# A change to a kernel

A Trainium2 kernel in raw Bass. Each change is traced through the code before it is run; then its result is given, and at the end why.

## The inputs

From the reference program:

~~~python
kernel_name = 'mk_dlrm_tower_d1_rec_r8_06a54d'
~~~

The reference program's inputs, by name, type and shape:

~~~text
r_dense_t: float32 [2048, 256]
ids: int32 [2048, 26]
tbl_0: float32 [1000, 64]
tbl_1: float32 [12500, 64]
tbl_2: float32 [125000, 64]
tbl_3: float32 [12500, 64]
tbl_4: float32 [12500, 64]
tbl_5: float32 [1250, 64]
tbl_6: float32 [12500, 64]
tbl_7: float32 [12500, 64]
tbl_8: float32 [1250, 64]
tbl_9: float32 [1000, 64]
tbl_10: float32 [1250, 64]
tbl_11: float32 [1250, 64]
tbl_12: float32 [12500, 64]
tbl_13: float32 [125000, 64]
tbl_14: float32 [12500, 64]
tbl_15: float32 [125000, 64]
tbl_16: float32 [1000, 64]
tbl_17: float32 [1000, 64]
tbl_18: float32 [12500, 64]
tbl_19: float32 [1250, 64]
tbl_20: float32 [1000, 64]
tbl_21: float32 [1250, 64]
tbl_22: float32 [1250, 64]
tbl_23: float32 [1000, 64]
tbl_24: float32 [1000, 64]
tbl_25: float32 [1250, 64]
W_top1: float32 [768, 512]
b_top1: float32 [512]
W_top2: float32 [512, 256]
b_top2: float32 [256]
W_top3: float32 [256, 1]
L0_rec_Wd: float32 [128, 256]
L0_rec_gd: float32 [128]
L0_rec_bd: float32 [128]
L0_rec_Ws: float32 [128, 64]
L0_rec_gs: float32 [128]
L0_rec_bs: float32 [128]
L0_rec_Wsi: float32 [32, 26]
L0_rec_gsi: float32 [32]
L0_rec_bsi: float32 [32]
L0_rec_Wl: float32 [512, 528]
L0_rec_gl: float32 [512]
L0_rec_bl: float32 [512]
~~~

## The kernel

This version passes the check below. Parts that the changes do not touch are left out, as marked.

~~~python
import numpy as np
import concourse.bass as bass
from concourse import mybir
from contextlib import ExitStack
F32 = mybir.dt.float32
AFFINE = ((range(0, 3), range(3, 10)), (range(10, 13), range(13, 20)), (range(20, 23), range(23, 30)), (range(30, 32), ()))
BF16 = mybir.dt.bfloat16
I32 = mybir.dt.int32
ACT = mybir.ActivationFunctionType
ALU = mybir.AluOpType
AX = mybir.AxisListType.X
N_SAMPLES, N_TABLES, D_EMB = 2048, 26, 64
D_DENSE, D_OUT, N_PROJ = 256, 128, 32
D_PAIR, D_USED = 512, 384
D_H1, D_H2 = 512, 256
P = 128
TILE = P
TILES = N_SAMPLES // TILE
GRP = 4
GROUPS = TILE // GRP
ROWS = GRP * N_TABLES
CHUNKS = 4
CG = GROUPS // CHUNKS
CP = CG // 2
QG = 4
QC = N_PROJ // QG
EPS = 1e-5
PARTS = 9
LAST_LAG = 6
STEPS = TILES + LAST_LAG
class Step:
    def __init__(self, k, u):
        self.k, self.u, self.fixed = k, u, isinstance(k, int)
    def live(self, lag):
        return not self.fixed or 0 <= 2 * self.k + self.u - lag < TILES
    def tile(self, lag):
        return self.k * 2 + (self.u - lag)
    def slot(self, lag):
        return (self.u - lag) % 2
    def visits(self, lag):
        return self.k + (self.u - lag) // 2
    def count(self, lag, per, more):
        return self.k * (2 * per) + ((self.u - lag) * per + more)
def wait(eng, sem, value):
    if not isinstance(value, int) or value > 0:
        eng.wait_ge(sem, value)
def run_steps(eng, step):
    first = LAST_LAG + LAST_LAG % 2
    for s in range(first):
        step(Step(s // 2, s % 2))
    with eng.Fori(first // 2, TILES // 2) as k:
        step(Step(k, 0))
        step(Step(k, 1))
    for s in range(TILES, STEPS):
        step(Step(s // 2, s % 2))
def build(nc, d, y_out):
    with ExitStack() as ctx:
        def sb(name, shape, dt=F32):
            return ctx.enter_context(nc.sbuf_tensor(name, shape, dt))
        def sem(name):
            return ctx.enter_context(nc.semaphore(name))
        def bank(name):
            return ctx.enter_context(nc.psum_tensor(name, [P, 512], F32))
        ident = sb("ident", [P, P])
# ... lines 65 to 90 left out
        wd = sb("wd", [P, 2, D_OUT])
# ... lines 92 to 94 left out
        w2 = sb("w2", [P, 4, D_H2])
        w3 = sb("w3", [P, 2])
        cols = sb("cols", [P, 14])
        b1, b2 = cols[:, 0:4], cols[:, 4:6]
        gl, bl = cols[:, 6:9], cols[:, 9:12]
        gd, bd = cols[:, 12:13], cols[:, 13:14]
        gsi_b = sb("gsi_b", [P, N_PROJ])
        bsi_b = sb("bsi_b", [P, N_PROJ])
        eps = sb("eps", [P, 1])
# ... lines 104 to 119 left out
        yn = [sb(f"yn{i}", [P, TILE, N_PROJ]) for i in range(2)]
        feat = [sb(f"feat{i}", [P, TILE, 1 + N_PROJ]) for i in range(2)]
        zc = [sb(f"zc{i}", [P, QG, GROUPS, QC]) for i in range(2)]
        zs = [sb(f"zs{i}", [P, GRP, GROUPS, QC]) for i in range(2)]
        dense_x = [sb(f"dense_x{i}", [P, 2, TILE]) for i in range(2)]
        dense_h = [sb(f"dense_h{i}", [P, 2, TILE]) for i in range(2)]
        x_raw = sb("x_raw", [P, D_OUT])
        x_junk = sb("x_junk", [P, D_OUT])
        x_stat = sb("x_stat", [P, 3])
        x_n = sb("x_n", [P, D_OUT])
        o_junk = sb("o_junk", [P, D_PAIR])
        o_stat = sb("o_stat", [P, 3])
        o_n = sb("o_n", [P, D_USED])
        h0 = sb("h0", [P, 3, TILE])
        h1 = sb("h1", [P, 4, TILE])
        h2 = sb("h2", [P, 2, TILE])
        y_all = sb("y_all", [P, TILES])
        pa, pw, pv = bank("pa"), bank("pw"), bank("pv")
        pt = [bank("pt0"), bank("pt1")]
        pz, po, ph = bank("pz"), bank("po"), bank("ph")
        early_loaded, late_loaded, ids_loaded = sem("early_loaded"), sem("late_loaded"), sem("ids_loaded")
        gathered = [[sem(f"gathered{i}_{c}") for c in range(CHUNKS)] for i in range(2)]
        dense_x_loaded = [sem(f"dense_x_loaded{i}") for i in range(2)]
# ... lines 143 to 145 left out
        rows_ready, idx_ready, chunk_open = sem("rows_ready"), sem("idx_ready"), sem("chunk_open")
        prep_pe, prep_dve = sem("prep_pe"), sem("prep_dve")
        emb_t_done, w_done, v_done, t_done = sem("emb_t_done"), sem("w_done"), sem("v_done"), sem("t_done")
        z_done, o_done, ot_done, x_done = sem("z_done"), sem("o_done"), sem("ot_done"), sem("x_done")
        h1_done, h2_done, xt_done, y_done = sem("h1_done"), sem("h2_done"), sem("xt_done"), sem("y_done")
        emb_t_ready, v_ready, sq_ready, affine_ready = sem("emb_t_ready"), sem("v_ready"), sem("sq_ready"), sem("affine_ready")
        q_sd_ready, y_sd_ready = sem("q_sd_ready"), sem("y_sd_ready")
        x_raw_ready, x_ss_ready, x_sd_ready, x_n_ready, x_ready = (
            sem("x_raw_ready"), sem("x_ss_ready"), sem("x_sd_ready"), sem("x_n_ready"), sem("x_ready"))
        o_ss_ready, o_sd_ready, o_n_ready = sem("o_ss_ready"), sem("o_sd_ready"), sem("o_n_ready")
        h0_ready, h1_ready, h2_ready, y_ready = sem("h0_ready"), sem("h1_ready"), sem("h2_ready"), sem("y_ready")
        prod_ready, q_ready, q_rstd_ready, emb_n_ready = sem("prod_ready"), sem("q_ready"), sem("q_rstd_ready"), sem("emb_n_ready")
        ss_ready, y_rstd_ready, yn_ready = sem("ss_ready"), sem("y_rstd_ready"), sem("yn_ready")
        zc_ready, x_rstd_ready, o_rstd_ready = sem("zc_ready"), sem("x_rstd_ready"), sem("o_rstd_ready")
        EARLY = 13
        LATE = 4
        N_PREP = 14
        block = ctx.enter_context(nc.Block())
        @block.sync
        def _(sp):
            sp.dma_start(ids[:], d["ids_t"][:, :]).then_inc(ids_loaded, 16)
            sp.dma_start(base[:], d["table_base"]).then_inc(ids_loaded, 16)
            for to, src in ((ident[:], d["ident"]), (centre[:], d["centre"]), (ws2[:, 0], d["Ws"]), (ws2[:, 1], d["Ws"]),
                            (gs_b[:], d["gs"].to_broadcast([P, D_OUT])), (wsi_raw[:], d["wsi_diag"]),
                            (wsi_mask[:], d["wsi_mask"]), (pick[:], d["pick"]),
                            (bs_b[:], d["bs"].to_broadcast([PARTS, D_OUT])), (cols[:], d["cols"]),
                            (gsi_b[:], d["gsi"].to_broadcast([P, N_PROJ])), (bsi_b[:], d["bsi"].to_broadcast([P, N_PROJ])),
                            (wd[:], d["wd_t"])):
                sp.dma_start(to, src).then_inc(early_loaded, 16)
            for to, src in ((wl[:], d["wl_sq"]), (w1[:], d["w1_k"]), (w2[:], d["w2_k"]), (w3[:], d["w3_k"])):
                sp.dma_start(to, src).then_inc(late_loaded, 16)
            def step(s):
                if s.live(1):
                    wait(sp, x_done, s.count(1, 1, -1))
                    sp.dma_start(dense_x[s.slot(1)][:], d["dense_t"][s.tile(1)]).then_inc(dense_x_loaded[s.slot(1)], 16)
                if s.live(4):
                    wait(sp, h1_done, s.count(4, 1, -1))
                    sp.dma_start(dense_h[s.slot(4)][:], d["dense_t"][s.tile(4)]).then_inc(dense_h_loaded[s.slot(4)], 16)
                if s.live(3):
                    wait(sp, zc_ready, s.count(3, 2, 2))
                    wait(sp, o_done, s.count(3, 1, -1))
                    for c in range(QG):
                        for j in range(GRP):
                            sp.dma_start(zs[s.slot(3)][32 * c:32 * c + 32, j], zc[s.slot(3)][32 * j:32 * j + 32, c]
                                         ).then_inc(zs_loaded[s.slot(3)], 16)
            run_steps(sp, step)
            sp.wait_ge(y_ready, TILES)
            sp.dma_start(y_out, y_all[:]).then_inc(out_stored, 16)
            sp.wait_ge(out_stored, 16)
        @block.gpsimd
        def _(pool):
            pool.wait_ge(ids_loaded, 32)
            nc.gpsimd.tensor_tensor(rows[:], ids[:], base[:].to_broadcast([ROWS, TILES * GROUPS]), ALU.add).then_inc(rows_ready, 1)
            pool.wait_ge(rows_ready, 1)
            def step(s):
                if not s.live(0):
                    return
                for c in range(CHUNKS):
                    wait(pool, gathered[s.slot(0)][c], s.visits(0) * (16 * CG))
                nc.gpsimd.tensor_copy(idx[s.slot(0)][:], rows[:, bass.ds(s.tile(0) * GROUPS, GROUPS)]).then_inc(idx_ready, 1)
                pool.wait_ge(idx_ready, s.count(0, 1, 1))
                for c in range(CHUNKS):
                    wait(pool, emb_n_ready, s.count(0, CHUNKS, c + 1 - 2 * CHUNKS))
                    pool.sem_inc(chunk_open)
                    for g in range(c * CG, (c + 1) * CG):
                        pool.indirect_dma_start(
                            emb[s.slot(0)][:, g], None, d["tables"],
                            bass.IndirectOffsetOnAxis(ap=idx[s.slot(0)][:, g:g + 1], axis=0),
                        ).then_inc(gathered[s.slot(0)][c], 16)
            run_steps(pool, step)
        @block.scalar
        def _(act):
            act.wait_ge(prep_dve, 1)
            def affine(s, projections):
                for p in projections if s.live(2) else ():
                    ins = nc.scalar.activation(feat[s.slot(2)][:, :, 1 + p], yn[s.slot(2)][:, :, p], ACT.Identity,
                                               bias=bsi_b[:, p:p + 1], scale=gsi_b[:, p:p + 1])
                    if p == N_PROJ - 1:
                        ins.then_inc(affine_ready, 1)
            def step(s):
                for c in range(CHUNKS):
                    if s.live(0):
                        wait(act, emb_t_done, s.count(0, CHUNKS, c + 1))
                        wait(act, w_done, s.count(0, CHUNKS, c + 1 - CHUNKS))
                        nc.scalar.copy(emb_t[:, c].rearrange("p a r -> p (a r)"), pa[:, 0:CP * ROWS]).then_inc(emb_t_ready, 1)
                    if s.live(1):
                        wait(act, v_done, s.count(1, CHUNKS, c + 1))
                        wait(act, t_done, s.count(1, 2 * CHUNKS, 2 * c + 2 - 2 * CHUNKS))
                        nc.scalar.copy(v[:, c], pv[:]).then_inc(v_ready, 1)
                    if s.live(1 if c == 0 else 0):
                        at, b = (1, CHUNKS - 1) if c == 0 else (0, c - 1)
                        wait(act, q_ready, s.count(at, CHUNKS, b + 1))
                        wait(act, q_rstd_ready, s.count(at, CHUNKS, b + 1 - CHUNKS))
                        nc.scalar.activation(q_sd[:, CG * b:CG * (b + 1)], q[:, CG * b:CG * (b + 1)], ACT.Sqrt, bias=eps[:ROWS]).then_inc(q_sd_ready, 1)
                    if s.live(2) and c == 0:
                        if s.fixed and s.tile(2) == 0:
                            act.wait_ge(early_loaded, 16 * EARLY)
                        wait(act, yn_ready, s.count(2, 2 * CHUNKS, 2 * CHUNKS))
                        wait(act, z_done, s.count(2, 2, -2))
                    affine(s, AFFINE[c][0])
                    if s.live(1):
                        for h in range(2):
                            n = 2 * c + h
                            wait(act, t_done, s.count(1, 2 * CHUNKS, n + 1))
                            wait(act, ss_ready, s.count(1, 2 * CHUNKS, n - 1))
                            nc.scalar.activation(sq[h][:].rearrange("p a b -> p (a b)"), pt[h][:], ACT.Square).then_inc(sq_ready, 1)
                    if s.live(2) and c == 2:
                        wait(act, x_rstd_ready, s.count(2, 1, 1))
                        wait(act, xt_done, s.count(2, 1, 0))
                        nc.scalar.activation(x_n[:], x_raw[:], ACT.Copy, scale=x_stat[:, 2:3]).then_inc(x_n_ready, 1)
                    affine(s, AFFINE[c][1])
                    if s.live(1):
                        wait(act, ss_ready, s.count(1, 2 * CHUNKS, 2 * c + 2))
                        wait(act, y_rstd_ready, s.count(1, CHUNKS, c + 1 - CHUNKS))
                        nc.scalar.activation(y_sd[:, c], ss[:, c], ACT.Sqrt, bias=eps[:], scale=1.0 / N_PROJ).then_inc(y_sd_ready, 1)
                    if c == 0:
                        if s.live(5):
                            wait(act, o_done, s.count(5, 1, 1))
                            wait(act, o_n_ready, s.count(5, 1, 0))
                            nc.scalar.activation(o_junk[:], po[:], ACT.Square, accum_out=o_stat[:, 0:1]).then_inc(o_ss_ready, 1)
                        if s.live(5):
                            wait(act, o_ss_ready, s.count(5, 1, 1))
                            nc.scalar.activation(o_stat[:, 1:2], o_stat[:, 0:1], ACT.Sqrt, bias=eps[:], scale=1.0 / D_PAIR).then_inc(o_sd_ready, 1)
                    if c == 1:
                        if s.live(2):
                            wait(act, x_raw_ready, s.count(2, 1, 1))
                            wait(act, x_rstd_ready, s.count(2, 1, 0))
                            nc.scalar.activation(x_junk[:], x_raw[:], ACT.Square, accum_out=x_stat[:, 0:1]).then_inc(x_ss_ready, 1)
                        if s.live(5):
                            wait(act, o_rstd_ready, s.count(5, 1, 1))
                            wait(act, ot_done, s.count(5, 1, 0))
                            nc.scalar.activation(o_n[:], po[:, 0:D_USED], ACT.Copy, scale=o_stat[:, 2:3]).then_inc(o_n_ready, 1)
                        if s.live(2):
                            wait(act, x_ss_ready, s.count(2, 1, 1))
                            nc.scalar.activation(x_stat[:, 1:2], x_stat[:, 0:1], ACT.Sqrt, bias=eps[:], scale=1.0 / D_OUT).then_inc(x_sd_ready, 1)
                    if c == 2:
                        if s.live(2):
                            wait(act, xt_done, s.count(2, 1, 1))
                        if s.live(5):
                            wait(act, ot_done, s.count(5, 1, 1))
                            for k in range(3):
                                last = nc.scalar.activation(h0[:, k], ph[:, P * k:P * (k + 1)], ACT.Identity,
                                                            bias=bl[:, k:k + 1], scale=gl[:, k:k + 1])
                            last.then_inc(h0_ready, 1)
                        if s.live(2):
                            nc.scalar.activation(feat[s.slot(2)][:].rearrange("p (g j) f -> p j g f", j=GRP)[:, :, :, 0],
                                                 ph[:, 384:512].rearrange("p (j g) -> p j g", j=GRP), ACT.Identity,
                                                 bias=bd, scale=gd).then_inc(x_ready, 1)
            run_steps(act, step)
        @block.vector
        def _(dve):
            links = [0]
            def link(ins):
                links[0] += 1
                ins.then_inc(prep_dve, 1)
                dve.wait_ge(prep_dve, links[0])
            nc.vector.memset(eps[:], EPS)
            nc.vector.memset(ones[:], 1.0)
# ... lines 304 to 324 left out
            for k in range(2):
                nc.vector.tensor_scalar(picked[:, k, 0], part_hi[:, k], pick[:, 3 * k:3 * k + 1], None, ALU.mult)
            dve.wait_ge(prep_dve, links[0])
            link(nc.vector.tensor_scalar(picked[:, 0, 2], part_lo[:, 0], pick[:, 2:3], None, ALU.mult))
            for k in range(2):
# ... lines 330 to 344 left out
            def step(s):
                for c in range(CHUNKS):
                    if s.live(1 if c == 0 else 0):
                        at, b = (1, CHUNKS - 1) if c == 0 else (0, c - 1)
                        g = slice(CG * b, CG * (b + 1))
                        wait(dve, q_sd_ready, s.count(at, CHUNKS, b + 1))
                        nc.vector.reciprocal(q_rstd[:, g], q_sd[:, g]).then_inc(q_rstd_ready, 1)
                        wait(dve, q_rstd_ready, s.count(at, CHUNKS, b + 1))
                        wait(dve, v_done, s.count(at, CHUNKS, b + 1 - CHUNKS))
                        nc.vector.tensor_tensor(emb_n[:, g], emb[s.slot(at)][:, g],
                                                q_rstd[:, g].unsqueeze(2).to_broadcast([ROWS, CG, D_EMB]),
                                                ALU.mult).then_inc(emb_n_ready, 1)
                    if s.live(3) and c % 2:
                        half = c // 2
                        wait(dve, z_done, s.count(3, 2, half + 1))
                        if half == 0:
                            wait(dve, zs_loaded[s.slot(3)], s.visits(3) * (16 * QG * GRP))
                        nc.vector.tensor_copy(zc[s.slot(3)][:, :, 16 * half:16 * (half + 1)],
                                              pz[:].rearrange("p (g c q) -> p c g q", c=QG, q=QC)).then_inc(zc_ready, 1)
                    if s.live(1):
                        for h in range(2):
                            wait(dve, sq_ready, s.count(1, 2 * CHUNKS, 2 * c + h + 1))
                            wait(dve, y_sd_ready, s.count(1, CHUNKS, c + 1 - CHUNKS))
                            nc.vector.reduce_sum(ss[:, c, h], sq[h][:], AX).then_inc(ss_ready, 1)
                    if s.live(0):
                        wait(dve, w_done, s.count(0, CHUNKS, c + 1))
                        nc.vector.tensor_tensor(prod[:], pw[0:ROWS].rearrange("p (a b) -> p a b", b=D_EMB),
                                                emb[s.slot(0)][:, CG * c:CG * (c + 1)], ALU.mult).then_inc(prod_ready, 1)
                    if s.live(1):
                        wait(dve, y_sd_ready, s.count(1, CHUNKS, c + 1))
                        nc.vector.reciprocal(y_rstd[:, c], y_sd[:, c]).then_inc(y_rstd_ready, 1)
                    if s.live(0):
                        wait(dve, prod_ready, s.count(0, CHUNKS, c + 1))
                        wait(dve, q_sd_ready, s.count(0, CHUNKS, c + 1 - CHUNKS))
                        nc.vector.reduce_sum(q[:, CG * c:CG * (c + 1)], prod[:], AX).then_inc(q_ready, 1)
                    if s.live(1):
# ... lines 381 to 383 left out
                        for h in range(2):
                            out = yn[s.slot(1)][:].rearrange("p (a h j) f -> p h a j f", h=2, j=GRP)[:, h, CP * c:CP * (c + 1)]
                            nc.vector.tensor_tensor(
                                out, pt[h][:].rearrange("p (a j f) -> p a j f", a=CP, j=GRP),
                                y_rstd[:, c, h].rearrange("p (a j) -> p a j", a=CP).unsqueeze(3).to_broadcast([P, CP, GRP, N_PROJ]),
                                ALU.mult).then_inc(yn_ready, 1)
                    if c == 0:
                        if s.live(2):
                            wait(dve, x_done, s.count(2, 1, 1))
                            if s.live(6):
                                wait(dve, h2_done, s.count(6, 1, 1))
                            wait(dve, x_n_ready, s.count(2, 1, 0))
                            nc.vector.tensor_copy(x_raw[:], ph[:, 384:512]).then_inc(x_raw_ready, 1)
                        if s.live(6):
                            wait(dve, h2_done, s.count(6, 1, 1))
                            for m in range(2):
                                last = nc.vector.tensor_scalar(h2[:, m], ph[:, P * m:P * (m + 1)], b2[:, m:m + 1], 0.0, ALU.add, ALU.max)
                            last.then_inc(h2_ready, 1)
                    if c == 1 and s.live(6):
                        wait(dve, y_done, s.count(6, 1, 1))
                        nc.vector.tensor_copy(y_all[:, bass.ds(s.tile(6), 1)], ph[:, 0:1]).then_inc(y_ready, 1)
                    if c == 3 and s.live(5):
                        wait(dve, h1_done, s.count(5, 1, 1))
                        for m in range(4):
                            last = nc.vector.tensor_scalar(h1[:, m], ph[:, P * m:P * (m + 1)], b1[:, m:m + 1], 0.0, ALU.add, ALU.max)
                        last.then_inc(h1_ready, 1)
                    if s.live(2) and c == 1:
                        wait(dve, x_sd_ready, s.count(2, 1, 1))
                        wait(dve, x_n_ready, s.count(2, 1, 0))
                        nc.vector.reciprocal(x_stat[:, 2:3], x_stat[:, 1:2]).then_inc(x_rstd_ready, 1)
                    if s.live(5) and c == 0:
                        wait(dve, o_sd_ready, s.count(5, 1, 1))
                        nc.vector.reciprocal(o_stat[:, 2:3], o_stat[:, 1:2]).then_inc(o_rstd_ready, 1)
            run_steps(dve, step)
        @block.tensor
        def _(pe):
            pe.wait_ge(early_loaded, 16 * EARLY)
            ws_flat = ws2[:].rearrange("p h d -> p (h d)")
            nc.tensor.matmul(pa[:, 0:P], centre[:], ws_flat, start=True, stop=True).then_inc(prep_pe, 1)
            nc.tensor.matmul(pw[:, 0:P], ws_flat, centre[:], start=True, stop=True).then_inc(prep_pe, 1)
            pe.wait_ge(prep_dve, 5)
            nc.tensor.matmul(pv[:, 0:D_EMB], wc2[:], wc2[:, 0:D_EMB], start=True, stop=True).then_inc(prep_pe, 1)
            nc.tensor.matmul(pz[0:PARTS, 0:P], ones[:], wsi[:], start=True, stop=True).then_inc(prep_pe, 1)
            def step(s):
                for c in range(CHUNKS):
                    if s.live(0):
                        pe.wait_ge(gathered[s.slot(0)][c], (s.visits(0) + 1) * (16 * CG))
                        wait(pe, emb_t_ready, s.count(0, CHUNKS, c))
                        if s.fixed and s.tile(0) == 0 and c == 0:
                            pe.wait_ge(prep_dve, N_PREP)
                        for a in range(CP):
                            g = CG * c + 2 * a
                            last = nc.tensor.transpose(pa[:, ROWS * a:ROWS * (a + 1)],
                                                       emb[s.slot(0)][:, g:g + 2].rearrange("p g d -> p (g d)"), ident[:ROWS, :ROWS])
                        last.then_inc(emb_t_done, 1)
                    if s.live(1):
                        wait(pe, emb_n_ready, s.count(1, CHUNKS, c + 1))
                        wait(pe, v_ready, s.count(1, CHUNKS, c))
                        for a in range(CP):
                            g = CG * c + 2 * a
                            last = nc.tensor.matmul(pv[:, P * a:P * (a + 1)], emb_n[:, g:g + 2].rearrange("p g d -> p (g d)"), wsi[:],
                                                    start=True, stop=True)
                        last.then_inc(v_done, 1)
                    if s.live(3):
                        if c == 0:
                            wait(pe, affine_ready, s.count(3, 1, 1))
                            wait(pe, x_ready, s.count(3, 1, 1))
                        if c % 2 == 0:
                            wait(pe, zc_ready, s.count(3, 2, c // 2))
                        for g in range(CG * c, CG * (c + 1)):
                            for j in range(GRP):
                                t = feat[s.slot(3)][:, GRP * g + j]
                                col = N_PROJ * (g % 16)
                                last = nc.tensor.matmul(pz[32 * j:32 * j + 32, col:col + N_PROJ], t[:, 1:1 + N_PROJ], t[:, 0:N_PROJ],
                                                        start=True, stop=True)
                        if c % 2:
                            last.then_inc(z_done, 1)
                    if s.live(1):
                        wait(pe, v_ready, s.count(1, CHUNKS, c + 1))
                        for h in range(2):
                            wait(pe, yn_ready, s.count(1, 2 * CHUNKS, 2 * c + h - 1))
                            hd = slice(D_EMB * h, D_EMB * (h + 1))
                            nc.tensor.matmul(pt[h][:], wg_t[hd, :], v[hd, c], start=True, stop=False)
                            nc.tensor.matmul(pt[h][:], bs_rows[:], s_rows[:].rearrange("r a b -> r (a b)"),
                                             start=False, stop=True).then_inc(t_done, 1)
                    if s.live(0):
                        wait(pe, emb_t_ready, s.count(0, CHUNKS, c + 1))
                        wait(pe, prod_ready, s.count(0, CHUNKS, c))
                        for a in range(CP):
                            last = nc.tensor.matmul(pw[0:ROWS, P * a:P * (a + 1)], emb_t[:, c, a], gram[:], start=True, stop=True)
                        last.then_inc(w_done, 1)
                    if s.live(4) and c >= 2:
                        if c == 2:
                            if s.fixed and s.tile(4) == 0:
                                pe.wait_ge(prep_dve, N_PREP + 3)
                            pe.wait_ge(zs_loaded[s.slot(4)], (s.visits(4) + 1) * (16 * QG * GRP))
                            wait(pe, o_n_ready, s.count(4, 1, 0))
                        for k in range(4 * (c - 2), 4 * (c - 2) + 4):
                            last = nc.tensor.matmul(po[:], zs[s.slot(4)][:].rearrange("p j g q -> p (j g) q")[:, :, k], wl[:, k],
                                                    start=(k == 0), stop=(k == QC - 1))
                        if c == 3:
                            last.then_inc(o_done, 1)
                    if c == 0:
                        if s.live(6):
                            wait(pe, h1_ready, s.count(6, 1, 1))
                            for m in range(2):
                                for k in range(4):
                                    last = nc.tensor.matmul(ph[:, P * m:P * (m + 1)], w2[:, k, P * m:P * (m + 1)], h1[:, k], start=(k == 0), stop=(k == 3))
                            last.then_inc(h2_done, 1)
                        if s.live(2):
                            if s.fixed and s.tile(2) == 0:
                                pe.wait_ge(prep_dve, N_PREP + 3)
                            pe.wait_ge(dense_x_loaded[s.slot(2)], (s.visits(2) + 1) * 16)
                            wait(pe, x_ready, s.count(2, 1, 0))
                            for k in range(2):
                                last = nc.tensor.matmul(ph[:, 384:512], dense_x[s.slot(2)][:, k], wd[:, k], start=(k == 0), stop=(k == 1))
                            last.then_inc(x_done, 1)
                    if c == 1 and s.live(6):
                        wait(pe, h2_ready, s.count(6, 1, 1))
                        wait(pe, x_raw_ready, s.count(2, 1, 1) if s.live(2) else 0)
                        for k in range(2):
                            last = nc.tensor.matmul(ph[:, 0:1], h2[:, k], w3[:, k:k + 1], start=(k == 0), stop=(k == 1))
                        last.then_inc(y_done, 1)
                    if c == 2:
                        wait(pe, y_ready, s.count(6, 1, 1) if s.live(6) else 0)
                        if s.live(5):
                            wait(pe, o_n_ready, s.count(5, 1, 1))
                            for k in range(3):
                                last = nc.tensor.transpose(ph[:, P * k:P * (k + 1)], o_n[:, P * k:P * (k + 1)], ident[:])
                            last.then_inc(ot_done, 1)
                        if s.live(2):
                            wait(pe, x_raw_ready, s.count(2, 1, 1))
                            wait(pe, x_n_ready, s.count(2, 1, 1))
                            nc.tensor.transpose(ph[:, 384:512], x_n[:], ident[:]).then_inc(xt_done, 1)
                    if c == 3 and s.live(5):
                        if s.fixed and s.tile(5) == 0:
                            pe.wait_ge(late_loaded, 16 * LATE)
                        wait(pe, h0_ready, s.count(5, 1, 1))
                        wait(pe, x_ready, s.count(2, 1, 1) if s.live(2) else 0)
                        pe.wait_ge(dense_h_loaded[s.slot(5)], (s.visits(5) + 1) * 16)
                        for m in range(4):
                            for k in range(5):
                                rhs = h0[:, k] if k < 3 else dense_h[s.slot(5)][:, k - 3]
                                last = nc.tensor.matmul(ph[:, P * m:P * (m + 1)], w1[:, k, P * m:P * (m + 1)], rhs, start=(k == 0), stop=(k == 4))
                        last.then_inc(h1_done, 1)
            run_steps(pe, step)
def constants():
    ident = np.eye(P, dtype=np.float32)
    centre = (np.eye(P) - 1.0 / P).astype(np.float32)
    mask = np.kron(np.eye(GRP), np.ones((N_TABLES, N_PROJ))).astype(np.float32)
    pick = np.zeros((PARTS, 6), np.float32)
    for r in range(PARTS):
        pick[r, r // 3] = 1.0
        pick[r, 3 + r % 3] = 1.0
    return ident, centre, mask, pick
def kernel(**inputs):
    import concourse.bacc as bacc
# ... lines 541 to 544 left out
    ident, centre, mask, pick = constants()
# ... lines 546 to 555 left out
    arrays = {
        "tables": np.concatenate(tables),
        "ids_t": a["ids"].reshape(TILES * GROUPS, ROWS).T,
        "table_base": np.tile(first, GRP)[:, None],
# ... lines 560 to 572 left out
    d = {k: nc.dram_tensor("in_" + k, v.shape, mybir.dt.from_np(v.dtype), kind="ExternalInput").ap() for k, v in arrays.items()}
    y = nc.dram_tensor("y", (P, TILES), F32, kind="ExternalOutput").ap()
# ... lines 575 to 578 left out
~~~

## The check

Each version is built for the chip and then run in the instruction-level simulator with its race detector on. The run must end, and the outputs must be finite and agree with the reference within bounds. A version can fail by a data race, a semaphore race, a deadlock, NaN or inf, wrong values, a read of memory that it has not written, or a refusal by the build. The simulator fills memory that was never written with NaN and refuses most reads of bytes that still belong to an earlier tile.

## Change 1, to the kernel above

~~~diff
--- before.py
+++ after.py
@@ -3,7 +3,8 @@
 from concourse import mybir
 from contextlib import ExitStack
 F32 = mybir.dt.float32
-AFFINE = ((range(0, 3), range(3, 10)), (range(10, 13), range(13, 20)), (range(20, 23), range(23, 30)), (range(30, 32), ()))
+AFFINE_ACT = ((range(0, 2), range(2, 4)), (range(4, 6), range(6, 10)), (range(10, 12), range(12, 16)), (range(16, 18), range(18, 20)))
+AFFINE_DVE = (range(20, 23), range(23, 26), range(26, 29), range(29, 32))
 BF16 = mybir.dt.bfloat16
 I32 = mybir.dt.int32
 ACT = mybir.ActivationFunctionType
@@ -26,7 +27,7 @@
 QC = N_PROJ // QG
 EPS = 1e-5
 PARTS = 9
-LAST_LAG = 6
+LAST_LAG = 5
 STEPS = TILES + LAST_LAG
 class Step:
     def __init__(self, k, u):
@@ -156,6 +157,7 @@
         h0_ready, h1_ready, h2_ready, y_ready = sem("h0_ready"), sem("h1_ready"), sem("h2_ready"), sem("y_ready")
         prod_ready, q_ready, q_rstd_ready, emb_n_ready = sem("prod_ready"), sem("q_ready"), sem("q_rstd_ready"), sem("emb_n_ready")
         ss_ready, y_rstd_ready, yn_ready = sem("ss_ready"), sem("y_rstd_ready"), sem("yn_ready")
+        affine_dve_ready = sem("affine_dve_ready")
         zc_ready, x_rstd_ready, o_rstd_ready = sem("zc_ready"), sem("x_rstd_ready"), sem("o_rstd_ready")
         EARLY = 13
         LATE = 4
@@ -220,7 +222,7 @@
                 for p in projections if s.live(2) else ():
                     ins = nc.scalar.activation(feat[s.slot(2)][:, :, 1 + p], yn[s.slot(2)][:, :, p], ACT.Identity,
                                                bias=bsi_b[:, p:p + 1], scale=gsi_b[:, p:p + 1])
-                    if p == N_PROJ - 1:
+                    if p == AFFINE_ACT[-1][-1][-1]:
                         ins.then_inc(affine_ready, 1)
             def step(s):
                 for c in range(CHUNKS):
@@ -237,56 +239,62 @@
                         wait(act, q_ready, s.count(at, CHUNKS, b + 1))
                         wait(act, q_rstd_ready, s.count(at, CHUNKS, b + 1 - CHUNKS))
                         nc.scalar.activation(q_sd[:, CG * b:CG * (b + 1)], q[:, CG * b:CG * (b + 1)], ACT.Sqrt, bias=eps[:ROWS]).then_inc(q_sd_ready, 1)
+                    if s.live(5) and c == 0:
+                        wait(act, o_done, s.count(5, 1, 1))
+                        wait(act, o_n_ready, s.count(5, 1, 0))
+                        nc.scalar.activation(o_junk[:], po[:], ACT.Square, accum_out=o_stat[:, 0:1]).then_inc(o_ss_ready, 1)
+                        wait(act, o_ss_ready, s.count(5, 1, 1))
+                        nc.scalar.activation(o_stat[:, 1:2], o_stat[:, 0:1], ACT.Sqrt, bias=eps[:], scale=1.0 / D_PAIR).then_inc(o_sd_ready, 1)
                     if s.live(2) and c == 0:
                         if s.fixed and s.tile(2) == 0:
                             act.wait_ge(early_loaded, 16 * EARLY)
                         wait(act, yn_ready, s.count(2, 2 * CHUNKS, 2 * CHUNKS))
                         wait(act, z_done, s.count(2, 2, -2))
-                    affine(s, AFFINE[c][0])
+                    affine(s, AFFINE_ACT[c][0])
                     if s.live(1):
                         for h in range(2):
                             n = 2 * c + h
                             wait(act, t_done, s.count(1, 2 * CHUNKS, n + 1))
                             wait(act, ss_ready, s.count(1, 2 * CHUNKS, n - 1))
                             nc.scalar.activation(sq[h][:].rearrange("p a b -> p (a b)"), pt[h][:], ACT.Square).then_inc(sq_ready, 1)
-                    if s.live(2) and c == 2:
-                        wait(act, x_rstd_ready, s.count(2, 1, 1))
-                        wait(act, xt_done, s.count(2, 1, 0))
-                        nc.scalar.activation(x_n[:], x_raw[:], ACT.Copy, scale=x_stat[:, 2:3]).then_inc(x_n_ready, 1)
-                    affine(s, AFFINE[c][1])
+                    if s.live(5) and c == 0:
+                        wait(act, o_rstd_ready, s.count(5, 1, 1))
+                        wait(act, ot_done, s.count(5, 1, 0))
+                        nc.scalar.activation(o_n[:], po[:, 0:D_USED], ACT.Copy, scale=o_stat[:, 2:3]).then_inc(o_n_ready, 1)
+                    affine(s, AFFINE_ACT[c][1])
                     if s.live(1):
                         wait(act, ss_ready, s.count(1, 2 * CHUNKS, 2 * c + 2))
                         wait(act, y_rstd_ready, s.count(1, CHUNKS, c + 1 - CHUNKS))
                         nc.scalar.activation(y_sd[:, c], ss[:, c], ACT.Sqrt, bias=eps[:], scale=1.0 / N_PROJ).then_inc(y_sd_ready, 1)
                     if c == 0:
-                        if s.live(5):
-                            wait(act, o_done, s.count(5, 1, 1))
-                            wait(act, o_n_ready, s.count(5, 1, 0))
-                            nc.scalar.activation(o_junk[:], po[:], ACT.Square, accum_out=o_stat[:, 0:1]).then_inc(o_ss_ready, 1)
-                        if s.live(5):
-                            wait(act, o_ss_ready, s.count(5, 1, 1))
-                            nc.scalar.activation(o_stat[:, 1:2], o_stat[:, 0:1], ACT.Sqrt, bias=eps[:], scale=1.0 / D_PAIR).then_inc(o_sd_ready, 1)
-                    if c == 1:
-                        if s.live(2):
-                            wait(act, x_raw_ready, s.count(2, 1, 1))
-                            wait(act, x_rstd_ready, s.count(2, 1, 0))
-                            nc.scalar.activation(x_junk[:], x_raw[:], ACT.Square, accum_out=x_stat[:, 0:1]).then_inc(x_ss_ready, 1)
-                        if s.live(5):
-                            wait(act, o_rstd_ready, s.count(5, 1, 1))
-                            wait(act, ot_done, s.count(5, 1, 0))
-                            nc.scalar.activation(o_n[:], po[:, 0:D_USED], ACT.Copy, scale=o_stat[:, 2:3]).then_inc(o_n_ready, 1)
-                        if s.live(2):
-                            wait(act, x_ss_ready, s.count(2, 1, 1))
-                            nc.scalar.activation(x_stat[:, 1:2], x_stat[:, 0:1], ACT.Sqrt, bias=eps[:], scale=1.0 / D_OUT).then_inc(x_sd_ready, 1)
-                    if c == 2:
-                        if s.live(2):
-                            wait(act, xt_done, s.count(2, 1, 1))
+                        if s.live(2):
+                            wait(act, x_done, s.count(2, 1, 1))
                         if s.live(5):
                             wait(act, ot_done, s.count(5, 1, 1))
                             for k in range(3):
                                 last = nc.scalar.activation(h0[:, k], ph[:, P * k:P * (k + 1)], ACT.Identity,
                                                             bias=bl[:, k:k + 1], scale=gl[:, k:k + 1])
                             last.then_inc(h0_ready, 1)
+                        if s.live(2):
+                            wait(act, x_n_ready, s.count(2, 1, 0))
+                            nc.scalar.copy(x_raw[:], ph[:, 384:512]).then_inc(x_raw_ready, 1)
+                            wait(act, x_raw_ready, s.count(2, 1, 1))
+                            wait(act, x_rstd_ready, s.count(2, 1, 0))
+                            nc.scalar.activation(x_junk[:], x_raw[:], ACT.Square, accum_out=x_stat[:, 0:1]).then_inc(x_ss_ready, 1)
+                            wait(act, x_ss_ready, s.count(2, 1, 1))
+                            nc.scalar.activation(x_stat[:, 1:2], x_stat[:, 0:1], ACT.Sqrt, bias=eps[:], scale=1.0 / D_OUT).then_inc(x_sd_ready, 1)
+                    if c == 1 and s.live(2):
+                        wait(act, x_rstd_ready, s.count(2, 1, 1))
+                        wait(act, xt_done, s.count(2, 1, 0))
+                        nc.scalar.activation(x_n[:], x_raw[:], ACT.Copy, scale=x_stat[:, 2:3]).then_inc(x_n_ready, 1)
+                    if c == 2:
+                        if s.live(2):
+                            wait(act, xt_done, s.count(2, 1, 1))
+                        if s.live(5):
+                            wait(act, h2_done, s.count(5, 1, 1))
+                            for m in range(2):
+                                last = nc.scalar.activation(h2[:, m], ph[:, P * m:P * (m + 1)], ACT.Relu, bias=b2[:, m:m + 1])
+                            last.then_inc(h2_ready, 1)
                         if s.live(2):
                             nc.scalar.activation(feat[s.slot(2)][:].rearrange("p (g j) f -> p j g f", j=GRP)[:, :, :, 0],
                                                  ph[:, 384:512].rearrange("p (j g) -> p j g", j=GRP), ACT.Identity,
@@ -361,11 +369,17 @@
                             wait(dve, zs_loaded[s.slot(3)], s.visits(3) * (16 * QG * GRP))
                         nc.vector.tensor_copy(zc[s.slot(3)][:, :, 16 * half:16 * (half + 1)],
                                               pz[:].rearrange("p (g c q) -> p c g q", c=QG, q=QC)).then_inc(zc_ready, 1)
+                    if s.live(5) and c == 0:
+                        wait(dve, o_sd_ready, s.count(5, 1, 1))
+                        nc.vector.reciprocal(o_stat[:, 2:3], o_stat[:, 1:2]).then_inc(o_rstd_ready, 1)
                     if s.live(1):
                         for h in range(2):
                             wait(dve, sq_ready, s.count(1, 2 * CHUNKS, 2 * c + h + 1))
                             wait(dve, y_sd_ready, s.count(1, CHUNKS, c + 1 - CHUNKS))
                             nc.vector.reduce_sum(ss[:, c, h], sq[h][:], AX).then_inc(ss_ready, 1)
+                    if s.live(2) and c == 1:
+                        wait(dve, x_sd_ready, s.count(2, 1, 1))
+                        nc.vector.reciprocal(x_stat[:, 2:3], x_stat[:, 1:2]).then_inc(x_rstd_ready, 1)
                     if s.live(0):
                         wait(dve, w_done, s.count(0, CHUNKS, c + 1))
                         nc.vector.tensor_tensor(prod[:], pw[0:ROWS].rearrange("p (a b) -> p a b", b=D_EMB),
@@ -387,33 +401,23 @@
                                 out, pt[h][:].rearrange("p (a j f) -> p a j f", a=CP, j=GRP),
                                 y_rstd[:, c, h].rearrange("p (a j) -> p a j", a=CP).unsqueeze(3).to_broadcast([P, CP, GRP, N_PROJ]),
                                 ALU.mult).then_inc(yn_ready, 1)
-                    if c == 0:
-                        if s.live(2):
-                            wait(dve, x_done, s.count(2, 1, 1))
-                            if s.live(6):
-                                wait(dve, h2_done, s.count(6, 1, 1))
-                            wait(dve, x_n_ready, s.count(2, 1, 0))
-                            nc.vector.tensor_copy(x_raw[:], ph[:, 384:512]).then_inc(x_raw_ready, 1)
-                        if s.live(6):
-                            wait(dve, h2_done, s.count(6, 1, 1))
-                            for m in range(2):
-                                last = nc.vector.tensor_scalar(h2[:, m], ph[:, P * m:P * (m + 1)], b2[:, m:m + 1], 0.0, ALU.add, ALU.max)
-                            last.then_inc(h2_ready, 1)
-                    if c == 1 and s.live(6):
-                        wait(dve, y_done, s.count(6, 1, 1))
-                        nc.vector.tensor_copy(y_all[:, bass.ds(s.tile(6), 1)], ph[:, 0:1]).then_inc(y_ready, 1)
-                    if c == 3 and s.live(5):
+                    if s.live(2):
+                        if c == 0:
+                            wait(dve, yn_ready, s.count(2, 2 * CHUNKS, 2 * CHUNKS))
+                            wait(dve, z_done, s.count(2, 2, -2))
+                        for p in AFFINE_DVE[c]:
+                            last = nc.vector.tensor_scalar(feat[s.slot(2)][:, :, 1 + p], yn[s.slot(2)][:, :, p],
+                                                           gsi_b[:, p:p + 1], bsi_b[:, p:p + 1], ALU.mult, ALU.add)
+                        if c == CHUNKS - 1:
+                            last.then_inc(affine_dve_ready, 1)
+                    if c == 1 and s.live(5):
                         wait(dve, h1_done, s.count(5, 1, 1))
                         for m in range(4):
                             last = nc.vector.tensor_scalar(h1[:, m], ph[:, P * m:P * (m + 1)], b1[:, m:m + 1], 0.0, ALU.add, ALU.max)
                         last.then_inc(h1_ready, 1)
-                    if s.live(2) and c == 1:
-                        wait(dve, x_sd_ready, s.count(2, 1, 1))
-                        wait(dve, x_n_ready, s.count(2, 1, 0))
-                        nc.vector.reciprocal(x_stat[:, 2:3], x_stat[:, 1:2]).then_inc(x_rstd_ready, 1)
-                    if s.live(5) and c == 0:
-                        wait(dve, o_sd_ready, s.count(5, 1, 1))
-                        nc.vector.reciprocal(o_stat[:, 2:3], o_stat[:, 1:2]).then_inc(o_rstd_ready, 1)
+                    if c == 3 and s.live(5):
+                        wait(dve, y_done, s.count(5, 1, 1))
+                        nc.vector.tensor_copy(y_all[:, bass.ds(s.tile(5), 1)], ph[:, 0:1]).then_inc(y_ready, 1)
             run_steps(dve, step)
         @block.tensor
         def _(pe):
@@ -447,6 +451,7 @@
                     if s.live(3):
                         if c == 0:
                             wait(pe, affine_ready, s.count(3, 1, 1))
+                            wait(pe, affine_dve_ready, s.count(3, 1, 1))
                             wait(pe, x_ready, s.count(3, 1, 1))
                         if c % 2 == 0:
                             wait(pe, zc_ready, s.count(3, 2, c // 2))
@@ -485,47 +490,51 @@
                             last.then_inc(o_done, 1)
                     if c == 0:
                         if s.live(6):
-                            wait(pe, h1_ready, s.count(6, 1, 1))
-                            for m in range(2):
-                                for k in range(4):
-                                    last = nc.tensor.matmul(ph[:, P * m:P * (m + 1)], w2[:, k, P * m:P * (m + 1)], h1[:, k], start=(k == 0), stop=(k == 3))
-                            last.then_inc(h2_done, 1)
-                        if s.live(2):
-                            if s.fixed and s.tile(2) == 0:
-                                pe.wait_ge(prep_dve, N_PREP + 3)
-                            pe.wait_ge(dense_x_loaded[s.slot(2)], (s.visits(2) + 1) * 16)
-                            wait(pe, x_ready, s.count(2, 1, 0))
-                            for k in range(2):
-                                last = nc.tensor.matmul(ph[:, 384:512], dense_x[s.slot(2)][:, k], wd[:, k], start=(k == 0), stop=(k == 1))
-                            last.then_inc(x_done, 1)
-                    if c == 1 and s.live(6):
-                        wait(pe, h2_ready, s.count(6, 1, 1))
-                        wait(pe, x_raw_ready, s.count(2, 1, 1) if s.live(2) else 0)
-                        for k in range(2):
-                            last = nc.tensor.matmul(ph[:, 0:1], h2[:, k], w3[:, k:k + 1], start=(k == 0), stop=(k == 1))
-                        last.then_inc(y_done, 1)
-                    if c == 2:
-                        wait(pe, y_ready, s.count(6, 1, 1) if s.live(6) else 0)
+                            wait(pe, y_ready, s.count(6, 1, 1))
+                        if s.live(3):
+                            wait(pe, x_ready, s.count(3, 1, 1))
                         if s.live(5):
                             wait(pe, o_n_ready, s.count(5, 1, 1))
                             for k in range(3):
                                 last = nc.tensor.transpose(ph[:, P * k:P * (k + 1)], o_n[:, P * k:P * (k + 1)], ident[:])
                             last.then_inc(ot_done, 1)
                         if s.live(2):
-                            wait(pe, x_raw_ready, s.count(2, 1, 1))
-                            wait(pe, x_n_ready, s.count(2, 1, 1))
-                            nc.tensor.transpose(ph[:, 384:512], x_n[:], ident[:]).then_inc(xt_done, 1)
-                    if c == 3 and s.live(5):
+                            if s.fixed and s.tile(2) == 0:
+                                pe.wait_ge(prep_dve, N_PREP + 3)
+                            pe.wait_ge(dense_x_loaded[s.slot(2)], (s.visits(2) + 1) * 16)
+                            for k in range(2):
+                                last = nc.tensor.matmul(ph[:, 384:512], dense_x[s.slot(2)][:, k], wd[:, k], start=(k == 0), stop=(k == 1))
+                            last.then_inc(x_done, 1)
+                    if c == 1 and s.live(5):
                         if s.fixed and s.tile(5) == 0:
                             pe.wait_ge(late_loaded, 16 * LATE)
                         wait(pe, h0_ready, s.count(5, 1, 1))
-                        wait(pe, x_ready, s.count(2, 1, 1) if s.live(2) else 0)
+                        if s.live(2):
+                            wait(pe, x_raw_ready, s.count(2, 1, 1))
                         pe.wait_ge(dense_h_loaded[s.slot(5)], (s.visits(5) + 1) * 16)
                         for m in range(4):
                             for k in range(5):
                                 rhs = h0[:, k] if k < 3 else dense_h[s.slot(5)][:, k - 3]
                                 last = nc.tensor.matmul(ph[:, P * m:P * (m + 1)], w1[:, k, P * m:P * (m + 1)], rhs, start=(k == 0), stop=(k == 4))
                         last.then_inc(h1_done, 1)
+                    if c == 2:
+                        if s.live(5):
+                            wait(pe, h1_ready, s.count(5, 1, 1))
+                            for m in range(2):
+                                for k in range(4):
+                                    last = nc.tensor.matmul(ph[:, P * m:P * (m + 1)], w2[:, k, P * m:P * (m + 1)], h1[:, k], start=(k == 0), stop=(k == 3))
+                            last.then_inc(h2_done, 1)
+                        if s.live(2):
+                            wait(pe, x_raw_ready, s.count(2, 1, 1))
+                            wait(pe, x_n_ready, s.count(2, 1, 1))
+                            nc.tensor.transpose(ph[:, 384:512], x_n[:], ident[:]).then_inc(xt_done, 1)
+                    if c == 3 and s.live(5):
+                        wait(pe, h2_ready, s.count(5, 1, 1))
+                        if s.live(2):
+                            wait(pe, x_ready, s.count(2, 1, 1))
+                        for k in range(2):
+                            last = nc.tensor.matmul(ph[:, 0:1], h2[:, k], w3[:, k:k + 1], start=(k == 0), stop=(k == 1))
+                        last.then_inc(y_done, 1)
             run_steps(pe, step)
 def constants():
     ident = np.eye(P, dtype=np.float32)
~~~

### Trace

1. The diff in order.
- `AFFINE` is split into `AFFINE_ACT` (p 0–19) and `AFFINE_DVE` (p 20–31).
- `LAST_LAG` goes from 6 to 5.
- Semaphore `affine_dve_ready` is added, and the `affine_ready` increment moves to the last ACT projection.
- ACT: the o statistics (`po`, `o_stat`, `o_n`) move forward in c0. `h0`, `x_raw` and the x statistics go to c0, `x_n` to c1, and `h2` moves from DVE to c2.
- DVE: the two reciprocals move, `feat` columns 21–32 are added, `h1` goes to c1 and `y_all` to c3 at lag 5.
- PE: bank `ph` is reused in a new order. c0 holds the o_n transposes and the x product, c1 h1, c2 h2 and the x transpose, c3 y.

2. Loop bounds. `first = 5 + 1 = 6`, so the fixed steps are still 0..5. The loop runs k = 3..7 (s = 6..15), and the tail is s = 16..20. At s = 20, `tile(5)` is 15, so `y_ready` reaches 16, as `sp.wait_ge(y_ready, TILES)` needs. PE still has `if s.live(6): wait(pe, y_ready, s.count(6, 1, 1))`. At s = 6 that asks for 1, given at step 5 c3. At s = 20 it asks for 15, given at step 19. In the loop `live(6)` is true with s at least 6, so no count goes wrong.

3. Projection coverage. ACT takes 0-1, 2-3, 4-5, 6-9, 10-11, 12-15, 16-17 and 18-19. DVE takes 20-22, 23-25, 26-28 and 29-31. All 32 are covered once. `AFFINE_ACT[-1][-1][-1]` is 19, the last one ACT issues in c3, so `affine_ready` still counts one per tile after all ACT work. ACT is strict FIFO.

4. Can DVE read `yn` early, or miss its parameters? At step s it waits `yn_ready` at 8(s-2)+8. For s = 2 that is 8, all of tile 0, written in step 1. `gsi_b` and `bsi_b` are among the 13 early loads. PE waits for all 13 first, and DVE has waited on `w_done` from PE long before s = 2. Both scalars are fp32 `[P,1]` pointers, which agrees with the same-dtype rule, and all operands start at partition 0.

5. Can DVE overwrite `yn` while an affine still reads it? Tile t is read at step t+2, and the slot is rewritten at step t+3 c0. Lines 381 to 383 are left out, so the ACT side's wait is not visible. A printed chain exists anyway: at step t+3 c0 PE waits `affine_ready` and `affine_dve_ready` at t+1, then issues the `pt` products. ACT squares them after `t_done`, and DVE waits `sq_ready` before writing `yn`. That orders both readers. For t = 0, step 3 has `live(3)`, so the chain holds from the first trip.

6. `feat` reuse. DVE and ACT wait `z_done` at 2(s-2)-2. For s = 4 that is 2, tile 0's two halves finished in step 3, and slot 0 is free. The writers touch different bytes: column 0 and 1–20 by ACT, 21–32 by DVE. PE waits on all three completion semaphores at lag 3 before z.

7. Bank `ph`, middle trip s = 8. PE c0 waits `y_ready` 3 (the DVE read of tile 2), `x_ready` 6 (the ACT read of tile 5) and `o_n_ready` 4. It then writes columns 0:384 and 384:512. ACT waits `x_done` 7 before any `ph` read, and since x is issued after the transposes, no PE write is in flight. It reads `h0`, then `x_raw`. PE c1 waits `h0_ready` 4 and `x_raw_ready` 7, then fills all 512 columns; DVE reads after `h1_done` 4.

8. Same trip, c2 and c3. PE waits `h1_ready` 4, writes h2 in 0:256, then transposes x into 384:512. Could ACT read h2 during that transpose, which would be a bank collision? ACT issues `wait(act, xt_done, s.count(2, 1, 1))` ahead of `h2_done`, so both writes are complete. PE c3 waits `h2_ready` and also `x_ready` 7 before writing column 0. DVE reads after `y_done`, and PE c0 of step 9 waits `y_ready` 4. No two engines meet in the bank.

9. Edges of `ph`. For s = 2..4 there is no lag 5, and PE goes from `x_done` to `x_raw_ready` and `x_n_ready`, then the transpose. The x product at s = 3 waits `x_ready` 1. For s = 18..20 there is no lag 2: ACT waits `ot_done` and later `h2_done`, and PE waits `h0_ready`, `h1_ready` and `h2_ready`. The setup wait `N_PREP + 3` still precedes the first x product, and `late_loaded` precedes w1, hence w2 and w3.

10. The removed wait on `x_n_ready` before the `x_stat[:, 2:3]` reciprocal. Tile t's `x_sd_ready` comes from ACT after `wait(act, x_n_ready, s.count(2, 1, 0))`, so the previous reader of that column has finished. `x_raw` is guarded by the same wait, and its Square waits `x_raw_ready`. The sqrt waits `x_ss_ready`. For `o_stat`, the Square waits the previous `o_n_ready`, and `o_n` waits `o_rstd_ready` and the previous `ot_done`.

11. Other buffers. `h2` is rewritten after `h2_done`, which PE issues after the older y product; matmuls complete in order. `h1` and `h0` are guarded likewise by `h1_done` and `ot_done`. `dense_h` at step s waits `h1_done` s-5, covering tile s-6, which held that slot. `po` is rewritten after `o_n_ready` s-4, covering tile s-5.

12. Deadlock in c0. ACT's o sqrt needs only `o_done` from the previous step. DVE's reciprocal precedes its `reduce_sum`, and before it waits only on `q_sd_ready`, which ACT gives first. ACT then squares `pt`, for which PE issued t before its `o_n_ready` wait. ACT gives `o_n`, PE continues with ot and x, and ACT then reads. `y_sd` needs DVE's sums, which need only `sq_ready`. No cycle.

13. Deadlock in c1 to c3. PE c1 needs `h0_ready` and `x_raw_ready`, both given at the end of ACT c0. DVE c1 needs `x_sd_ready` from ACT c0 and gives `x_rstd_ready` before its `h1_done` wait. ACT c1 gives `x_n`, and PE c2 then has `h1_ready` and `x_n_ready`. ACT c2 waits `xt_done` after serving emb_t, v, squares and `y_sd`, so PE can reach the transpose. PE c3 has both ACT results, and DVE's y copy is last. The next z wait needs `affine_dve_ready`, issued before that y copy.

14. Semaphore owners. `x_raw_ready` and `h2_ready` are now incremented by ACT alone, their DVE increments being deleted. `affine_dve_ready` belongs to DVE alone. Counts are one per tile.

15. Values. DVE multiply then add equals scale and bias. `ACT.Relu` with `b2` equals add then max 0. Relu is in every table set.

16. Weighing. The riskiest new access is ACT's h2 read of `ph` beside the x transpose, closed by the `xt_done` wait ahead of it. Next is DVE's `yn` read against the slot's rewrite, closed by `wait(pe, affine_dve_ready, s.count(3, 1, 1))`. No fault is found, and the forecast is a pass; the left-out lines 381 to 383 leave a little doubt.

Verdict before the run: it passes the check (chance of passing: 90 in 100).

### Result

The version passed the check.

## Why change 1 passed

A near version failed with a data race:

~~~text
RaceCondition: Single-core race (core 0)
READ(yn1) without proper synchronization with prior op WRITE(yn1) which is DVE instruction #905, but this READ is only synchronized with DVE instructions through #904.
Prior Instruction I-3249 : DVE TensorTensor wait:S[y_rstd_ready]>=64 out=[dt.float32@yn1_set+3072:[[4096, 128], [256, 4], [1, 128]]] in=[dt.float32@pt0_set:[[512, 128], [1, 512]], dt.float32@y_rstd_set+96:[[128, 128], [1, 16], [0, 32]]] op=AluOpType.mult  update:S[yn_ready]++1
[cut]
~~~

From that version to this one:

~~~diff
--- before.py
+++ after.py
@@ -404,4 +404,5 @@
                     if s.live(2):
                         if c == 0:
+                            wait(dve, yn_ready, s.count(2, 2 * CHUNKS, 2 * CHUNKS))
                             wait(dve, z_done, s.count(2, 2, -2))
                         for p in AFFINE_DVE[c]:
~~~

The easiest break is a same-engine read-after-write. DVE writes `yn` for a tile at lag 1, and the new projection `tensor_scalar` on DVE reads it at lag 2. The Trainium skill's Vector engine page says the DRAIN does not make a same-engine read-after-write safe, as measured on consecutive DVE ops with no semaphore between them; the message reports this pair too, which has other DVE ops in between.

The line that closes it is `wait(dve, yn_ready, s.count(2, 2 * CHUNKS, 2 * CHUNKS))`, the only line that differs in the near version. The message names a write of `yn1` at offset 3072 from `pt0`, waiting `y_rstd_ready` for 64. That is c = 3, h = 0 of tile 15, written in step 16 and likely read in step 17; the reader's line is cut.

In earlier steps another chain orders the pair. Before the c = 0, h = 1 product PE waits `yn_ready` for 8(s-1), which covers every write of tile s-2; ACT squares after `t_done`, and DVE waits `sq_ready`. At step 17 `s.live(1)` is false, so that chain is gone. `z_done` is then awaited only at 28 and says nothing of tile 15's c = 3 writes. The explicit wait asks 8·15+8 = 128, the full count.

In the kernel before the change only ACT ran the projections, behind the same `yn_ready` count. Whether the near version reads stale bytes on a chip is not run.

The trace in hindsight. The forecast was right. Step 4 decided it by quoting the `yn_ready` count, but it never asked what else orders DVE against itself, nor looked at step 17; step 16 ranked other accesses as riskiest.

Step 12 has three false phrases. "needs only `o_done`": that path also waits `o_n_ready` and `o_ss_ready`. "before it waits only on `q_sd_ready`": DVE also waits `q_rstd_ready` and `v_done`. "which need only `sq_ready`": the sums also wait `y_sd_ready`. All of these are met, so its conclusion stands.

Step 5 named left-out lines 381 to 383 but rested on a printed chain. The pass settles their remaining doubt for the simulator only.

To carry over. When work is moved onto the engine that produces its input, check that the engine waits on its own completion semaphore, and test this in the tail steps, where an indirect chain through other engines can drop out.
